# A change to a kernel

A Trainium2 kernel in raw Bass for eight cores. Each change is traced through the code before it is run; then its result is given, and at the end why.

## The inputs

From the reference program:

~~~python
kernel_name = 'mk_decoder_postln_d2_seqx_r8_5637a0'
~~~

The reference program's inputs, by name, type and shape, before any split over the cores:

~~~text
x: float32 [32, 64, 128]
ctx_1024: float32 [32, 64, 128]
mask_BxS2_bf1: bool [32, 64]
L0_attn_Wq: float32 [128, 128]
L0_attn_bq: float32 [128]
L0_attn_Wk: float32 [128, 128]
L0_attn_bk: float32 [128]
L0_attn_Wv: float32 [128, 128]
L0_attn_bv: float32 [128]
L0_xattn_Wq: float32 [128, 128]
L0_xattn_bq: float32 [128]
L0_xattn_Wk: float32 [128, 128]
L0_xattn_bk: float32 [128]
L0_xattn_Wv: float32 [128, 128]
L0_xattn_bv: float32 [128]
L0_xattn_Wo: float32 [128, 128]
L0_xattn_bo: float32 [128]
L0_ffn_Wq: float32 [128, 128]
L0_ffn_bq: float32 [128]
L0_ffn_Wk: float32 [128, 128]
L0_ffn_bk: float32 [128]
L0_ffn_Wv: float32 [128, 128]
L0_ffn_bv: float32 [128]
L0_ffn_Wo: float32 [128, 128]
L0_ffn_bo: float32 [128]
L0_ffn_Wg: float32 [128, 8]
L0_ffn_bg: float32 [8]
L0_ffn_W1: float32 [8, 128, 512]
L0_ffn_b1: float32 [8, 512]
L0_ffn_W2: float32 [8, 512, 128]
L0_ffn_b2: float32 [8, 128]
L1_attn_w_qkv: float32 [128, 384]
L1_attn_b_qkv: float32 [384]
L1_attn_w_out: float32 [128, 128]
L1_attn_b_out: float32 [128]
L1_xattn_Wq: float32 [128, 128]
L1_xattn_bq: float32 [128]
L1_xattn_Wk: float32 [128, 128]
L1_xattn_bk: float32 [128]
L1_xattn_Wv: float32 [128, 128]
L1_xattn_bv: float32 [128]
L1_xattn_Wo: float32 [128, 128]
L1_xattn_bo: float32 [128]
L1_xattn_g0: float32 [128]
L1_xattn_b0: float32 [128]
L1_xattn_g1: float32 [128]
L1_xattn_b1: float32 [128]
L1_ffn_router_w: float32 [8, 128]
L1_ffn_w_gate: float32 [8, 256, 128]
L1_ffn_w_up: float32 [8, 256, 128]
L1_ffn_w_down: float32 [8, 128, 256]
~~~

## The kernel

This version passes the check below. Parts that the changes do not touch are left out, as marked.

~~~python
from contextlib import ExitStack
import concourse.bass as bass
from concourse import mybir
F32 = mybir.dt.float32
F16 = mybir.dt.float16
BF16 = mybir.dt.bfloat16
U8 = mybir.dt.uint8
ALU = mybir.AluOpType
ACT = mybir.ActivationFunctionType
AX = mybir.AxisListType.X
P = 128
D = 128
SEQ = 64
BATCH = 32
CORES = 8
CORE_SEQS = BATCH // CORES
TOKENS = CORE_SEQS * SEQ
TILES = TOKENS // P
PAIR = P // SEQ
HEADS = 16
HD = D // HEADS
GROUPS = 4
GH = HEADS // GROUPS
HALF = HEADS // 2 * SEQ
VW = HD + 1
E = 8
D0 = 512 // P
F1 = 256 // P
INNER = (D0, F1)
BANK = 512
RING = 4
HIDDEN = 6
BIASES, BIASED = 8, 3
LAG = 4
EPS = 1e-5
MHA_SCALE = float(HD) ** -0.5
ONE_SCALE = float(D) ** -0.5
ROPE_SCALE = 0.125
MASKED = -1e8
ATT = [["0q", "0k", "0v", "row 0v"],
# ... lines 41 to 44 left out
def att_width(name):
    return E if "gate" in name else D
W_OF = {}
W_PARTS = [0]
# ... lines 49 to 54 left out
W_ATT = W_PARTS[-1]
# ... lines 56 to 60 left out
W_MIX = W_DN1 + E * F1 * D
LOAD, PART = 2048, 512
COLS = ["0q", "0k", "0q partner", "0k partner", "m0k", "m2k", "m0q", "1q", "1k", "m1q", "m1k", "m2q", "m0v", "m1v"]
C_OF = {name: n for n, name in enumerate(COLS)}
C_B1 = len(COLS)
N_COLS = C_B1 + E * D0
K_ID, K_ROPE, K_BLOCK, K_GROUP = 0, P, P + SEQ, P + SEQ + GH
K_SIGN = K_GROUP + GROUPS
K_IOTA = K_SIGN + 1
K_ROPE_Q = K_IOTA + E
N_CONST = K_ROPE_Q + SEQ
H_X, H_CONST = 0, TOKENS
H_COLS = H_CONST + N_CONST
N_HEAD = H_COLS + N_COLS
CLOCK = {"start": (5, 0), "x0T": (1, 1), "v0": (2, 2), "o0": (1, 1), "v2ctx": (3, 3), "xT": (1, 1), "q": (1, 1), "m0.o": (0, 2),
# ... lines 76 to 78 left out
    def __init__(self, sem, steps, inc=1):
        self.sem, self.steps, self.inc, self.given = sem, list(steps), inc, 0
        self.value = {x: (n + 1) * inc for n, x in enumerate(self.steps)}
        assert len(self.value) == len(self.steps)
    def after(self, step):
        return self.sem, self.value[step]
    def done(self, step):
        assert self.steps[self.given] == step, (self.steps[self.given], step)
        self.given += 1
        return self.sem, self.inc
def tensor_steps():
    first = ["x0T", "qk0", "v0", "ctxT", "s0", "kctx", "pT0", "o0", "v2ctx"]
    heads = {m: [f"m{m}.xT", f"m{m}.q", f"m{m}.s0", f"m{m}.s1", f"m{m}.pT0", f"m{m}.pT1", f"m{m}.o", f"m{m}.oT", f"m{m}.w"]
             for m in range(3)}
    heads[1].insert(2, "m1.kv")
    heads[2].insert(2, "m2.qt")
    second = ["x2T", "qk1", "v1", "s1", "pT1", "o1", "w1", "zT", "g0", "gT", "gb"]
    return first + heads[0] + second + heads[1] + heads[2] + ["x6T", "g1"]
def q_by_scalar(m, i):
    return m == 1 or i == 1
def pt1_by_scalar(m, i):
    return m == 2 or i == 0
def scalar_steps(i):
    first = ["x0T", "ctxT", "p0", "k2", "pT0"]
    heads = {m: [f"m{m}.xT"] + [f"m{m}.q"] * q_by_scalar(m, i) + [f"m{m}.p0"] + ([f"m{m}.p1", f"m{m}.pt0"] if i else [f"m{m}.pt0", f"m{m}.p1"]) + [f"m{m}.pt1"] * pt1_by_scalar(m, i)
             + [f"m{m}.oT"] for m in range(3)}
    norm = {n: [f"{n}.ln", f"{n}.rstd"] for n in ("l0", "l1", "l2", "l3")}
    second = ["x2T", "q1", "p1", "pT1", "o1", "zT", "z16", "g0", "gT"]
    return (first + norm["l0"] + heads[0] + norm["l1"] + second + norm["l2"] + heads[1] + norm["l3"] + heads[2]
            + ["gelu", "x16", "x6T"])
def vector_steps(i):
    def norm(n, pool=False, affine=False):
        return [f"{n}.stats", f"{n}.var"] + [f"{n}.ve"] * pool + [f"{n}.a"] * affine + [n]
    first = ["q0", "k0", "v0", "nm0", "k0ctx", "vctx", "rec0", "y0"]
    heads = {m: [f"m{m}.q"] * (not q_by_scalar(m, i)) + ["m1.kbd", "m1.v"] * (m == 1) + ["m2.qt"] * (m == 2)
             + [f"m{m}.mx0", f"m{m}.sc0", f"m{m}.mx1", f"m{m}.sc1"] + [f"m{m}.pt1"] * (not pt1_by_scalar(m, i))
             + [f"m{m}.den", f"m{m}.o"] + ["m2.oq"] * (m == 2) for m in range(3)}
    second = ["k1", "v1", "xb", "nm1", "rec1", "z", "z16", "gnm", "grec", "gates0", "yx", "yb"]
    return (first + norm("l0") + ["v2ctx"] + heads[0] + norm("l1") + second + norm("l2") + heads[1] + norm("l3")
            + heads[2] + norm("la", True, True) + ["m2.shift", "m2.y"] + norm("lb", True, True) + norm("l4", True)
            + ["x16"] + norm("l5", True))
def pool_steps():
    return ["k0", "k2", "la", "lb", "l4", "l5"]
def build(nc, t):
    ctx = ExitStack()
    with ctx:
        def sb(name, shape, dt=F32):
            return ctx.enter_context(nc.sbuf_tensor(name, shape, dt))
        def sem(name):
            return ctx.enter_context(nc.semaphore(name))
# ... lines 129 to 138 left out
        idle = sb("idle", [P, BANK], F16)
        kmask8 = sb("kmask8", [P, TOKENS], U8)
        kmask = sb("kmask", [P, TILES, P])
        ctx_low = sb("ctx_low", [P, TILES, P])
# ... lines 143 to 165 left out
        rden = sb("rden", [P, TILES, HEADS])
        sm = sb("sm", [P, TILES, 4])
        stats = sb("stats", [P, TILES, 6])
        mv = sb("mv", [P, TILES, 2])
        ve = sb("ve", [P, TILES, 1])
        rstd = sb("rstd", [P, TILES, 1])
        ge = sb("ge", [P, TILES, E])
        gates = sb("gates", [P, 2, TILES, E])
        gatesT = sb("gatesT", [E, TILES, P])
        gw = sb("gw", [P, 12, TILES, E])
        gm = sb("gm", [P, 8, TILES])
        x16 = sb("x16", [P, 2, 2, TOKENS], F16)
        h32 = sb("h32", [P, HIDDEN, TOKENS])
        h16 = sb("h16", [P, HIDDEN, 2, TOKENS], F16)
        banks = {x: [ctx.enter_context(nc.psum_tensor(f"bank_{x}{i}", [P, BANK], F32)) for i in range(TILES)] for x in "abcx"}
        head_in, ctx_in = sem("head_in"), sem("ctx_in")
        watt_in = [sem(f"watt_in{n}") for n in range(len(W_PARTS) - 1)]
        mask_in, b2_in, stored = sem("mask_in"), sem("b2_in"), sem("stored")
        loads = [0, 2, 1, 3] + list(range(W_GA1 // LOAD, W_MIX // LOAD))
        parts = [x for e in range(E) for x in (W_UP0 // PART + e, W_DN0 // PART + e)] + list(range(W_GA1 // PART, W_MIX // PART))
        wmix32_in = [sem(f"wmix32_in{n}") for n in loads]
        wmix_hi_in = [sem(f"wmix_hi_in{n}") for n in loads]
        filled, rotated, masked, idle_filled = sem("filled"), sem("rotated"), sem("masked"), sem("idle_filled")
        wmix_lo = Signal(sem("wmix_lo"), parts)
        pe_did = [Signal(sem(f"tensor_did{i}"), tensor_steps()) for i in range(TILES)]
        act_did = [Signal(sem(f"scalar_did{i}"), scalar_steps(i)) for i in range(TILES)]
        dve_did = [Signal(sem(f"vector_did{i}"), vector_steps(i)) for i in range(TILES)]
        pool_did = [Signal(sem(f"pool_did{i}"), pool_steps()) for i in range(TILES)]
        chunks = [(f, n) for f in range(2) for n in range(E * INNER[f])]
        experts = [(f, e) for f in range(2) for e in range(E)]
        by_vector = [(0, n) for n in range(0, E * D0, 2)] + [(1, n) for n in range(E * F1)]
        lo_by_vector = [(0, n) for n in range(3, E * D0, 4)]
        up_full = Signal(sem("up_full"), chunks)
        silu_done = Signal(sem("silu_done"), [c for c in chunks if c[0]])
        h32_by_vector = Signal(sem("hidden_by_vector"), by_vector)
        h32_by_scalar = Signal(sem("hidden_by_scalar"), [c for c in chunks if c not in by_vector])
        hi_done = Signal(sem("hidden_hi"), chunks)
        lo_by_v = Signal(sem("hidden_lo_by_vector"), lo_by_vector)
        lo_by_pool = Signal(sem("hidden_lo_by_pool"), [c for c in chunks if c not in lo_by_vector])
        h_used = Signal(sem("hidden_used"), [(f, n) for f, n in chunks if (n + 1) % INNER[f]])
        y_full = Signal(sem("y_full"), experts)
        y_read = Signal(sem("y_read"), experts)
        gate_link = Signal(sem("gate_link"), range(22))
        gate_tanh = sem("gate_tanh")
        block = ctx.enter_context(nc.Block())
        def h32_after(c):
            return (h32_by_vector if c in h32_by_vector.value else h32_by_scalar).after(c)
        def lo_after(c):
            return (lo_by_v if c in lo_by_v.value else lo_by_pool).after(c)
        def used_after(c):
            f, n = c
            return h_used.after(c) if c in h_used.value else y_full.after((f, n // INNER[f]))
        def lockstep(chain):
            live = [chain(i) for i in range(TILES)]
            while live:
                live = [c for c in live if next(c, "ended") != "ended"]
        xs = head[:, H_X:H_X + TOKENS].rearrange("p (t d) -> p t d", t=TILES)
        kc = head[:, H_CONST:H_CONST + N_CONST]
        cols = head[:, H_COLS:H_COLS + N_COLS]
        def weight(name):
            return watt[:, W_OF[name]:W_OF[name] + att_width(name)]
        def parity(ap, u):
            return ap.rearrange("p (j u i) -> p u j i", u=2, i=HD)[:, u]
        def row(name):
            return weight("row " + name)
        def col(name):
            return cols[:, C_OF[name]:C_OF[name] + 1]
        def at_bank(x, i, a=0, n=P):
            return banks[x][i][:, a:a + n]
        def scores(i, hb):
            return banks["ab"[hb]][i][:].rearrange("p (h k) -> p h k", k=SEQ)
        def attended(i):
            return at_bank("b", i, 0, HEADS * VW).rearrange("p (h w) -> p h w", h=HEADS)
        def up_bank(n):
            return banks["ab"[n % 2]][n % RING // 2]
        def y_bank(e):
            return banks["x"][e % 2][:, 0:TOKENS]
        def by_seq(ap):
            return ap.rearrange("p (s k) -> p s k", s=PAIR)
        def blocks(ap):
            return ap.unsqueeze(1).broadcast_to([P, GH, P])
# ... lines 247 to 264 left out
        def _(pe):
            mm = nc.tensor.matmul
            def transpose(out, src, n=P):
                return nc.tensor.transpose(out, src, kc[0:n, K_ID:K_ID + n])
            def prod3(out, left, right, first=True, last=True, check=False):
                mm(out, left(0), right(0), start=first, stop=False, skip_group_check=check)
                mm(out, left(0), right(1), start=False, stop=False, skip_group_check=check)
                return mm(out, left(1), right(0), start=False, stop=last, skip_group_check=check)
            def keep_clock(step, i, x="a"):
                for _ in range(CLOCK[step][i]):
                    mm(banks[x][i][:], idle[:, 0:P], idle[:], start=True, stop=True)
            def project(out, name, src):
                return mm(out, weight(name), src, start=True, stop=True)
            def with_bias(out, name):
                mm(out, first_row[:], row(name), start=True, stop=False)
            def project_tokens(out, src, name):
                return mm(out, src, weight(name), start=True, stop=True)
            def values_of(out, name, src):
                for b in range(PAIR):
                    for u in range(2):
                        last = mm(out[64 * u:64 * u + 64, b * 64:(b + 1) * 64], src[:, b * SEQ:(b + 1) * SEQ], parity(weight(name), u),
                                  start=True, stop=True)
                return last
            def single(i, a):
                pe.wait_ge(*act_did[i].after("x2T" if a else "x0T"))
                if a == 0:
                    pe.wait_ge(rotated, 1)
# ... lines 292 to 339 left out
            def mha(i, m, normed):
# ... lines 341 to 360 left out
                yield
                pe.wait_ge(*(act_did if q_by_scalar(m, i) else dve_did)[i].after(f"m{m}.q"))
                pe.wait_ge(*(dve_did[i].after("m1.kbd") if m == 1 else pool_did[i].after(f"k{m}")))
                for g in range(GROUPS):
                    for b in range(PAIR):
# ... lines 366 to 371 left out
                def transposed(hb):
                    pe.wait_ge(*act_did[i].after(f"m{m}.p{hb}"))
                    for j in range(4):
                        last = transpose(at_bank("ca"[hb], i, j * P), probs[:, i, hb, j * P:(j + 1) * P])
                    last.then_inc(*pe_did[i].done(f"m{m}.pT{hb}"))
                def attend(hb):
                    pe.wait_ge(*(dve_did if hb and not pt1_by_scalar(m, i) else act_did)[i].after(f"m{m}.pt{hb}"))
                    for j in range(4):
                        for b in range(PAIR):
                            last = mm(at_bank("b", i, (4 * hb + j) * 2 * VW, 2 * VW)[64 * b:64 * b + 64], pt[:, i, hb, j * P + b * SEQ:j * P + (b + 1) * SEQ],
                                      vpad[m][:, i, b, 4 * hb + j].rearrange("p u w -> p (u w)"), start=True, stop=True)
                    if hb == 1:
                        last.then_inc(*pe_did[i].done(f"m{m}.o"))
                        keep_clock(f"m{m}.o", i)
# ... lines 386 to 401 left out
                yield
                pe.wait_ge(*dve_did[i].after("la" if m == 2 else f"m{m}.o"))
                transpose(at_bank("c", i), zs[:, i] if m == 2 else os_[:, i].rearrange("p h d -> p (h d)")).then_inc(*pe_did[i].done(f"m{m}.oT"))
                keep_clock("oT", i)
                if m < 2:
# ... lines 407 to 437 left out
            def gate_biases(i):
                pe.wait_ge(*dve_did[i].after("gates0"))
                transpose(at_bank("c", i, 3 * P)[0:E], gates[:, 0, i]).then_inc(*pe_did[i].done("gT"))
                yield
            def add_gate_biases(i):
                pe.wait_ge(*act_did[i].after("gT"))
                pe.wait_ge(b2_in, 16)
                mm(at_bank("c", i), gatesT[:, i], b2[:], start=True, stop=True).then_inc(*pe_did[i].done("gb"))
                yield
            def before_mixture1(i):
                pe.wait_ge(watt_in[3], 16)
                yield from mha(i, 1, "l2")
                yield from mha(i, 2, "l3")
                if i == 0:
                    for step in ("m2.y", "lb"):
                        pe.wait_ge(*dve_did[i].after(step))
                        keep_clock(step, i)
                pe.wait_ge(*dve_did[i].after("l4"))
                transpose(at_bank("x", i), xs[:, i]).then_inc(*pe_did[i].done("x6T"))
                keep_clock("x6T", i)
                yield
            def gate_scores(i):
                pe.wait_ge(*act_did[i].after("x6T"))
                mm(at_bank("c", i, P, E), xT[:, i], weight("gate 1"), start=True, stop=True).then_inc(*pe_did[i].done("g1"))
                yield
            def mixture(f):
                inner, total = INNER[f], E * INNER[f]
                down = (W_DN0, W_DN1)[f]
                for i in range(TILES):
                    pe.wait_ge(*dve_did[i].after(("z16", "x16")[f]))
                if f:
                    lockstep(gate_scores)
                for n in range(total + LAG):
                    if n < total:
                        if n >= RING:
                            if f:
                                pe.wait_ge(*h32_by_vector.after((1, n - RING)))
                            else:
                                pe.wait_ge(*hi_done.after((0, n - RING)))
                                pe.wait_ge(*h32_after((0, n - RING)))
                        ups = (W_GA1, W_UP1) if f else (W_UP0,)
                        for k, first in enumerate(ups):
                            at = first + n * D
                            pe.wait_ge(*wmix_lo.after(at // PART))
                            last = prod3(up_bank(n)[:, k * TOKENS:(k + 1) * TOKENS], lambda h: wmix[:, h, at:at + D], lambda h: x16[:, f, h])
                        last.then_inc(*up_full.done((f, n)))
                    if f == 0 and n == BIASES:
                        lockstep(gate_biases)
                    if f == 0 and n == BIASES + 2:
                        lockstep(add_gate_biases)
                    if n >= LAG:
                        c = n - LAG
                        e = c // inner
                        if c % inner == 0 and e >= 2:
                            pe.wait_ge(*y_read.after((f, e - 2)))
                        at = down + c * D
                        pe.wait_ge(*wmix_lo.after(at // PART))
                        pe.wait_ge(*lo_after((f, c)))
                        for i in range(TILES):
                            last = prod3(y_bank(e)[:, i * P:(i + 1) * P], lambda h: h16[:, c % HIDDEN, h, i * P:(i + 1) * P], lambda h: wmix[:, h, at:at + D],
                                         first=c % inner == 0 and i == 0, last=c % inner == inner - 1, check=True)
                        if c % inner == inner - 1:
                            last.then_inc(*y_full.done((f, e)))
                            if f == 0 and e == E - 1:
                                for i in range(TILES):
                                    keep_clock("y", i)
                        else:
                            last.then_inc(*h_used.done((f, c)))
            lockstep(before_mixture0)
            mixture(0)
# ... lines 508 to 510 left out
        def _(act):
            go = nc.scalar.activation
            def copied(i, step, dst, src):
                act.wait_ge(*pe_did[i].after(step))
                go(dst, src, ACT.Copy).then_inc(*act_did[i].done(step))
            def norm(i, name):
                act.wait_ge(*dve_did[i].after(f"{name}.var"))
                go(ve[:, i], mv[:, i, 1:2], ACT.Ln, bias=eps[:]).then_inc(*act_did[i].done(f"{name}.ln"))
                act.wait_ge(*act_did[i].after(f"{name}.ln"))
                go(rstd[:, i], ve[:, i], ACT.Exp, scale=-0.5).then_inc(*act_did[i].done(f"{name}.rstd"))
                yield
            def softmax(i, a):
                act.wait_ge(*dve_did[i].after(f"nm{a}"))
                go(p1[:, i], at_bank("x", i, 3 * P, SEQ), ACT.Exp, bias=sm[:, i, 1:2],
                   accum_out=sm[:, i, 2:3]).then_inc(*act_did[i].done(f"p{a}"))
                yield
                if a == 0:
                    act.wait_ge(*pe_did[i].after("kctx"))
                    go(k2T[:, i], at_bank("c", i, P), ACT.Identity, bias=col("m2k")).then_inc(*act_did[i].done("k2"))
                copied(i, f"pT{a}", p1T[:, i], at_bank("a", i, 2 * P)[0:SEQ])
                yield
            def mha(i, m):
                copied(i, f"m{m}.xT", xT[:, i], at_bank("x", i))
                yield
                if q_by_scalar(m, i):
                    act.wait_ge(*pe_did[i].after(f"m{m}.q"))
                    for g in range(GROUPS):
                        at = slice(32 * g, 32 * g + 32)
                        last = go(qz[at, i, g], at_bank("x", i, P)[at], ACT.Identity, bias=col(f"m{m}q")[at])
                    last.then_inc(*act_did[i].done(f"m{m}.q"))
                yield
                def exp(hb):
                    act.wait_ge(*dve_did[i].after(f"m{m}.sc{hb}"))
                    go(probs[:, i, hb], probs[:, i, hb], ACT.Exp, scale=MHA_SCALE).then_inc(*act_did[i].done(f"m{m}.p{hb}"))
                exp(0)
                if i:
                    exp(1)
                    yield
                act.wait_ge(*pe_did[i].after(f"m{m}.pT0"))
                go(pt[:, i, 0], banks["c"][i][:], ACT.Copy).then_inc(*act_did[i].done(f"m{m}.pt0"))
                if i == 0:
                    exp(1)
                yield
                if pt1_by_scalar(m, i):
                    act.wait_ge(*pe_did[i].after(f"m{m}.pT1"))
                    go(pt[:, i, 1], banks["a"][i][:], ACT.Copy).then_inc(*act_did[i].done(f"m{m}.pt1"))
                    if m == 2 and i == TILES - 1:
                        nc.scalar.preload_act_table_set("gelu_and_others")
# ... lines 559 to 561 left out
                if m < 2:
                    act.wait_ge(*pe_did[i].after(f"m{m}.oT"))
                    go(oT[:, i], at_bank("c", i), ACT.Identity, bias=col(f"m{m}v")).then_inc(*act_did[i].done(f"m{m}.oT"))
                    yield
                else:
                    copied(i, f"m{m}.oT", oT[:, i], at_bank("c", i))
            def before_mixture0(i):
# ... lines 569 to 572 left out
                yield from softmax(i, 0)
                act.wait_ge(filled, 3)
                yield from norm(i, "l0")
                yield from mha(i, 0)
                yield from norm(i, "l1")
                copied(i, "x2T", xT[:, i], at_bank("x", i))
                yield
                act.wait_ge(*pe_did[i].after("qk1"))
                act.wait_ge(rotated, 3)
                go(qT[:, i], at_bank("x", i, P), ACT.Identity, bias=col("1q"), scale=ONE_SCALE).then_inc(*act_did[i].done("q1"))
                yield
                yield from softmax(i, 1)
                copied(i, "o1", oT[:, i], at_bank("x", i))
                yield
                copied(i, "zT", xT[:, i], at_bank("x", i))
                go(x16[:, 0, 0, i * P:(i + 1) * P], at_bank("x", i), ACT.Copy).then_inc(*act_did[i].done("z16"))
                yield
                act.wait_ge(*dve_did[i].after("gnm"))
                go(ge[:, i], at_bank("c", i, P, E), ACT.Exp, bias=sm[:, i, 1:2], accum_out=sm[:, i, 2:3]).then_inc(*act_did[i].done("g0"))
                yield
            def gate_biases(i):
                copied(i, "gT", gatesT[:, i], at_bank("c", i, 3 * P)[0:E])
                yield
            def before_mixture1(i):
                yield from norm(i, "l2")
                yield from mha(i, 1)
                yield from norm(i, "l3")
                yield from mha(i, 2)
                act.wait_ge(*pe_did[i].after("m2.w"))
                go(ys[:, i], at_bank("x", i, 2 * P), ACT.Gelu).then_inc(*act_did[i].done("gelu"))
                if i == TILES - 1:
                    nc.scalar.preload_act_table_set("silu_and_others")
                yield
                act.wait_ge(*pe_did[i].after("x6T"))
                go(x16[:, 1, 0, i * P:(i + 1) * P], at_bank("x", i), ACT.Copy).then_inc(*act_did[i].done("x16"))
                yield
                act.wait_ge(*dve_did[i].after("x16"))
                copied(i, "x6T", xT[:, i], at_bank("x", i))
                yield
            def mixture0():
                for n in range(E * D0):
                    c = (0, n)
                    bias = cols[:, C_B1 + n:C_B1 + n + 1]
                    act.wait_ge(*up_full.after(c))
                    if n >= HIDDEN:
                        act.wait_ge(*used_after((0, n - HIDDEN)))
                    go(h16[:, n % HIDDEN, 0], up_bank(n)[:, 0:TOKENS], ACT.Relu, bias=bias).then_inc(*hi_done.done(c))
                    if c in h32_by_scalar.value:
                        if n >= HIDDEN:
                            act.wait_ge(*lo_after((0, n - HIDDEN)))
                        go(h32[:, n % HIDDEN], up_bank(n)[:, 0:TOKENS], ACT.Relu, bias=bias).then_inc(*h32_by_scalar.done(c))
                    if n == BIASES:
                        lockstep(gate_biases)
            def mixture1():
                for n in range(E * F1 + 1):
                    if n < E * F1:
                        c = (1, n)
                        act.wait_ge(*up_full.after(c))
                        if n >= HIDDEN:
                            act.wait_ge(*lo_after((1, n - HIDDEN)))
                        go(h32[:, n % HIDDEN], up_bank(n)[:, 0:TOKENS], ACT.Silu).then_inc(*silu_done.done(c))
                    if n == 3:
                        act.wait_ge(*gate_link.after(12))
                        go(gw[:, 2:4], gw[:, 0:2], ACT.Tanh, scale=0.5).then_inc(gate_tanh, 1)
                    if n >= 1:
                        c = (1, n - 1)
                        act.wait_ge(*h32_by_vector.after(c))
                        if n - 1 >= HIDDEN:
                            act.wait_ge(*used_after((1, n - 1 - HIDDEN)))
                        go(h16[:, (n - 1) % HIDDEN, 0], h32[:, (n - 1) % HIDDEN], ACT.Copy).then_inc(*hi_done.done(c))
            def weights(n):
                at = slice(W_PARTS[n], W_PARTS[n + 1])
                act.dma_start(watt[:, at], t["watt"][:, at]).then_inc(watt_in[n], 16)
            weights(0)
            nc.scalar.preload_act_table_set("natural_log_exp_and_others")
            act.dma_start(kmask8[:], t["mask"]).then_inc(mask_in, 16)
            weights(2)
            weights(3)
            act.wait_ge(head_in, 16)
            lockstep(before_mixture0)
            mixture0()
# ... lines 654 to 656 left out
        def _(dve):
            v = nc.vector
            tt, stt = v.tensor_tensor, v.scalar_tensor_tensor
            def norm_stats(i, name, src):
                v.bn_stats(stats[:, i], src).then_inc(*dve_did[i].done(f"{name}.stats"))
                dve.wait_ge(*dve_did[i].after(f"{name}.stats"))
                v.bn_aggr(mv[:, i], stats[:, i]).then_inc(*dve_did[i].done(f"{name}.var"))
            def norm(i, name, src, pool=False, gain=None, shift=None, dst=None):
                dst = xs[:, i] if dst is None else dst
                norm_stats(i, name, src)
                if pool:
                    dve.wait_ge(*dve_did[i].after(f"{name}.var"))
                    v.tensor_scalar(ve[:, i], mv[:, i, 1:2], EPS, None, ALU.add).then_inc(*dve_did[i].done(f"{name}.ve"))
                if gain is not None:
                    dve.wait_ge(*dve_did[i].after(f"{name}.var"))
                    stt(zs[:, i], src, mv[:, i, 0:1], gain, ALU.subtract, ALU.mult).then_inc(*dve_did[i].done(f"{name}.a"))
                yield
                dve.wait_ge(*(pool_did[i].after(name) if pool else act_did[i].after(f"{name}.rstd")))
                if gain is None:
                    last = v.tensor_scalar(dst, src, mv[:, i, 0:1], rstd[:, i], ALU.subtract, ALU.mult)
                else:
                    dve.wait_ge(*dve_did[i].after(f"{name}.a"))
                    last = stt(dst, zs[:, i], rstd[:, i], shift, ALU.mult, ALU.add)
                last.then_inc(*dve_did[i].done(name))
                yield
            def place_values(i, m, src, step):
                for u in range(2):
                    at = slice(64 * u, 64 * u + 64)
                    last = v.tensor_copy(vpad[m][at, i, :, :, u, 0:HD], src[at].rearrange("p (b j d) -> p b j d", b=PAIR, d=HD))
                last.then_inc(*dve_did[i].done(step))
            def single(i, a):
                dve.wait_ge(*pe_did[i].after(f"qk{a}"))
                if a == 0:
                    for n, (x, dst) in enumerate((("q", qT), ("k", kT))):
                        rope = kc[:, (K_ROPE_Q, K_ROPE)[n]:(K_ROPE_Q, K_ROPE)[n] + SEQ].unsqueeze(1).broadcast_to([P, PAIR, SEQ])
                        stt(by_seq(dst[:, i]), by_seq(at_bank("xc"[n], i, (P, 0)[n])), col(f"0{x}"), rope, ALU.add, ALU.mult).then_inc(*dve_did[i].done(f"{x}0"))
                else:
                    v.tensor_scalar(kT[:, i], at_bank("c", i), col("1k"), None, ALU.add).then_inc(*dve_did[i].done("k1"))
                dve.wait_ge(*pe_did[i].after(f"v{a}"))
                tt(v1[:, i], at_bank("a", i, 0, PAIR * D)[0:SEQ].rearrange("p (b d) -> p b d", b=PAIR), row(f"{a}v")[0:SEQ].unsqueeze(1).broadcast_to([SEQ, PAIR, D]),
                   ALU.add).then_inc(*dve_did[i].done(f"v{a}"))
                if a:
                    tt(zs[:, i], xs[:, i], row("1o"), ALU.add).then_inc(*dve_did[i].done("xb"))
                yield
                dve.wait_ge(*pe_did[i].after(f"s{a}"))
# ... lines 702 to 711 left out
            def mask():
                seqs = (lambda ap: ap.rearrange("p t (s k) -> p (t s) k", s=PAIR))
                dve.wait_ge(mask_in, 16)
                v.tensor_copy(kmask[:].rearrange("p t k -> p (t k)"), kmask8[:]).then_inc(masked, 1)
                dve.wait_ge(masked, 1)
                v.reduce_max(seq_any[:], seqs(kmask[:]), AX).then_inc(masked, 1)
                dve.wait_ge(masked, 2)
                tt(seqs(ctx_low[:]), seqs(kmask[:]), seq_any[:].unsqueeze(2).broadcast_to([P, TILES * PAIR, SEQ]), ALU.subtract).then_inc(masked, 1)
                dve.wait_ge(masked, 3)
                v.tensor_scalar(amask[:], ctx_low[:], -MASKED / MHA_SCALE, None, ALU.mult).then_inc(masked, 1)
            def context(i):
                dve.wait_ge(masked, 4)
                dve.wait_ge(*pe_did[i].after("kctx"))
                stt(k0T[:, i], at_bank("b", i, P), col("m0k"), kmask[:, i], ALU.add, ALU.mult).then_inc(*dve_did[i].done("k0ctx"))
                dve.wait_ge(filled, 3)
                place_values(i, 0, at_bank("b", i, 2 * P), "vctx")
                yield
            def mha(i, m):
# ... lines 730 to 736 left out
                if m == 2:
                    dve.wait_ge(*pe_did[i].after("m2.qt"))
                    dve.wait_ge(rotated, 4)
                    tt(qt[:, i], at_bank("c", i), row("m2q"), ALU.add).then_inc(*dve_did[i].done("m2.qt"))
                yield
                for hb in range(2):
# ... lines 743 to 745 left out
                    tt(probs[:, i, hb].rearrange("p (h k) -> p h k", k=SEQ), scores(i, hb),
                       mx[:, i, hb].unsqueeze(2).broadcast_to([P, HEADS // 2, SEQ]), ALU.subtract).then_inc(*dve_did[i].done(f"m{m}.sc{hb}"))
                yield
                if not pt1_by_scalar(m, i):
# ... lines 750 to 755 left out
                dve.wait_ge(*dve_did[i].after(f"m{m}.den"))
                tt(os_[:, i], attended(i)[:, :, 0:HD], rden[:, i].unsqueeze(2).broadcast_to([P, HEADS, HD]), ALU.mult).then_inc(*dve_did[i].done(f"m{m}.o"))
                yield
            def residual(i, m, name):
                dve.wait_ge(*pe_did[i].after(f"m{m}.w"))
                yield from norm(i, name, at_bank("x", i, 2 * P))
            def before_mixture0(i):
# ... lines 763 to 777 left out
                at = slice(i * P, (i + 1) * P)
                tt(x16[:, 0, 1, at], at_bank("x", i), x16[:, 0, 0, at], ALU.subtract).then_inc(*dve_did[i].done("z16"))
                yield
                dve.wait_ge(*pe_did[i].after("g0"))
                v.reduce_max(sm[:, i, 1:2], at_bank("c", i, P, E), AX, negate=True).then_inc(*dve_did[i].done("gnm"))
                yield
            def gates0(i):
                dve.wait_ge(*act_did[i].after("g0"))
                v.reciprocal(sm[:, i, 3:4], sm[:, i, 2:3]).then_inc(*dve_did[i].done("grec"))
                dve.wait_ge(*dve_did[i].after("grec"))
                v.tensor_scalar(gates[:, 0, i], ge[:, i], sm[:, i, 3:4], None, ALU.mult).then_inc(*dve_did[i].done("gates0"))
                yield
            def residuals(i):
                tt(ys[:, i], zs[:, i], xs[:, i], ALU.add).then_inc(*dve_did[i].done("yx"))
                yield
            def add_biases(i):
                dve.wait_ge(*pe_did[i].after("gb"))
                dve.wait_ge(*y_read.after((0, BIASED - 1)))
                tt(ys[:, i], ys[:, i], at_bank("c", i), ALU.add).then_inc(*dve_did[i].done("yb"))
                yield
            def weigh(f, e):
                dve.wait_ge(*y_full.after((f, e)))
                if e == 0:
                    if f == 0:
                        for i in range(TILES):
                            dve.wait_ge(*dve_did[i].after("yx"))
                    else:
                        dve.wait_ge(*gate_link.after(21))
                else:
                    dve.wait_ge(*y_read.after((f, e - 1)))
                    if f == 0 and e == BIASED:
                        for i in range(TILES):
                            dve.wait_ge(*dve_did[i].after("yb"))
                for i in range(TILES):
                    src = xs if f and e == 0 else ys
                    dst = at_bank("c", i, 2 * P) if f == 0 and e == E - 1 else ys[:, i]
                    last = stt(dst, y_bank(e)[:, i * P:(i + 1) * P], gates[:, f, i, e:e + 1], src[:, i], ALU.mult, ALU.add)
                last.then_inc(*y_read.done((f, e)))
            def mixture0():
                inner = D0
                for n in range(E * D0 + LAG):
                    c = (0, n)
                    if n == 3:
                        lockstep(residuals)
                    if c in h32_by_vector.value:
                        bias = cols[:, C_B1 + n:C_B1 + n + 1]
                        dve.wait_ge(*hi_done.after(c))
                        if n >= HIDDEN:
                            dve.wait_ge(*lo_after((0, n - HIDDEN)))
                        v.tensor_scalar(h32[:, n % HIDDEN], up_bank(n)[:, 0:TOKENS], bias, 0.0, ALU.add, ALU.max).then_inc(*h32_by_vector.done(c))
                    if c in lo_by_v.value:
                        dve.wait_ge(*hi_done.after(c))
                        dve.wait_ge(*h32_after(c))
                        tt(h16[:, n % HIDDEN, 1], h32[:, n % HIDDEN], h16[:, n % HIDDEN, 0], ALU.subtract).then_inc(*lo_by_v.done(c))
                    if n >= LAG and (n - LAG) % inner == inner - 1:
                        weigh(0, (n - LAG) // inner)
                        if (n - LAG) // inner == BIASED - 1:
                            lockstep(add_biases)
            def gates1():
                t1, t2, one1, one2, lg, ab, k1, k2, masked, tmp = (gw[:, n] for n in (0, 1, 4, 5, 6, 7, 8, 9, 10, 11))
                tanhs, kept = gw[:, 2:4], gw[:, 8:10]
                m1, m2, c1, c2, r1, r2 = (gm[:, n] for n in (0, 1, 2, 3, 6, 7))
                iota = kc[:, K_IOTA:K_IOTA + E].unsqueeze(1).broadcast_to([P, TILES, E])
                def spread(ap):
                    return ap.unsqueeze(2).broadcast_to([P, TILES, E])
                def first_of(vals, top, c, onehot, n):
                    tt(onehot, vals, spread(top), ALU.is_equal).then_inc(*gate_link.done(n))
                    dve.wait_ge(*gate_link.after(n))
                    stt(tmp, onehot, -float(E), iota, ALU.mult, ALU.add).then_inc(*gate_link.done(n + 1))
                    dve.wait_ge(*gate_link.after(n + 1))
                    yield
                    v.tensor_reduce(c, tmp, AX, ALU.min).then_inc(*gate_link.done(n + 2))
                    dve.wait_ge(*gate_link.after(n + 2))
                    tt(onehot, tmp, spread(c), ALU.is_equal).then_inc(*gate_link.done(n + 3))
                    dve.wait_ge(*gate_link.after(n + 3))
                    yield
                for i in range(TILES):
                    dve.wait_ge(*pe_did[i].after("g1"))
                    last = v.tensor_copy(lg[:, i], at_bank("c", i, P, E))
                last.then_inc(*gate_link.done(0))
                dve.wait_ge(*gate_link.after(0))
                v.reduce_max(m1, lg, AX)
                stt(ab, lg, -1.0, lg, ALU.mult, ALU.max).then_inc(*gate_link.done(1))
                dve.wait_ge(*gate_link.after(1))
                yield
                yield from first_of(lg, m1, c1, one1, 2)
                tt(t1, lg, spread(m1), ALU.subtract)
                stt(masked, one1, -1e30, lg, ALU.mult, ALU.add).then_inc(*gate_link.done(6))
                dve.wait_ge(*gate_link.after(6))
                v.reduce_max(m2, masked, AX)
                tt(k1, ab, spread(m1), ALU.max).then_inc(*gate_link.done(7))
                dve.wait_ge(*gate_link.after(7))
                yield
                yield from first_of(masked, m2, c2, one2, 8)
                tt(t2, masked, spread(m2), ALU.subtract)
                tt(k2, ab, spread(m2), ALU.max).then_inc(*gate_link.done(12))
                dve.wait_ge(*gate_link.after(12))
                stt(k1, k1, -0.02, t1, ALU.mult, ALU.is_le)
# ... lines 876 to 883 left out
                v.reciprocal(gw[:, 10:12], gw[:, 10:12])
                tt(kept, kept, tanhs, ALU.mult).then_inc(*gate_link.done(15))
                dve.wait_ge(*gate_link.after(15))
                yield
                tt(kept, kept, gw[:, 10:12], ALU.mult).then_inc(*gate_link.done(16))
                dve.wait_ge(*gate_link.after(16))
                yield
# ... lines 891 to 895 left out
                yield
                tt(one1, one1, spread(r1), ALU.mult).then_inc(*gate_link.done(19))
                tt(one2, one2, spread(r2), ALU.mult).then_inc(*gate_link.done(20))
                dve.wait_ge(*gate_link.after(20))
                tt(gates[:, 1], one1, one2, ALU.add).then_inc(*gate_link.done(21))
                yield
            def mixture1():
                inner = F1
                gating = gates1()
                for _ in range(3):
                    next(gating)
                for n in range(E * F1 + LAG):
                    if n < E * F1:
                        c = (1, n)
                        dve.wait_ge(*silu_done.after(c))
                        tt(h32[:, n % HIDDEN], up_bank(n)[:, TOKENS:2 * TOKENS], h32[:, n % HIDDEN], ALU.mult).then_inc(*h32_by_vector.done(c))
                    for _ in range({0: 3, 1: 1, 3: 3, 4: 9}.get(n, 0)):
                        next(gating, None)
                    if n >= LAG and (n - LAG) % inner == inner - 1:
                        weigh(1, (n - LAG) // inner)
            def before_mixture1(i):
                if i == 0:
                    dve.wait_ge(watt_in[3], 16)
                    tt(row("m2q"), row("m2q"), row("m2v"), ALU.add).then_inc(rotated, 1)
                dve.wait_ge(*y_read.after((0, E - 1)))
                yield from norm(i, "l2", at_bank("c", i, 2 * P))
# ... lines 922 to 925 left out
                dve.wait_ge(*dve_did[i].after("m2.o"))
                tt(flat, flat, qt[:, i], ALU.add).then_inc(*dve_did[i].done("m2.oq"))
                dve.wait_ge(*dve_did[i].after("m2.oq"))
                yield from norm(i, "la", flat, pool=True, gain=row("g0"), shift=row("b0"), dst=zs[:, i])
                if i == 0:
                    yield
                tt(cs[:, i], xs[:, i], row("b1"), ALU.add).then_inc(*dve_did[i].done("m2.shift"))
                dve.wait_ge(*act_did[i].after("gelu"))
                tt(ys[:, i], ys[:, i], zs[:, i], ALU.add).then_inc(*dve_did[i].done("m2.y"))
                dve.wait_ge(*dve_did[i].after("m2.y"))
                yield from norm(i, "lb", ys[:, i], pool=True, gain=row("g1"), shift=cs[:, i], dst=ys[:, i])
                dve.wait_ge(*dve_did[i].after("lb"))
                yield from norm(i, "l4", ys[:, i], pool=True)
                dve.wait_ge(*act_did[i].after("x16"))
                at = slice(i * P, (i + 1) * P)
                tt(x16[:, 1, 1, at], at_bank("x", i), x16[:, 1, 0, at], ALU.subtract).then_inc(*dve_did[i].done("x16"))
                yield
            def leave(i):
                dve.wait_ge(*y_read.after((1, E - 1)))
                yield from norm(i, "l5", ys[:, i], pool=True)
            v.memset(idle[:], 0.0).then_inc(idle_filled, 1)
            dve.wait_ge(head_in, 16)
            at, partner = C_OF["0q"], C_OF["0q partner"]
            dve.wait_ge(watt_in[0], 16)
            old, new = (ap.rearrange("p (c two) -> p two c", two=2) for ap in (watt[:, 0:2 * D], rot[:]))
            tt(new[:, 0], old[:, 0], old[:, 1], ALU.subtract)
            tt(new[:, 1], old[:, 1], old[:, 0], ALU.add).then_inc(rotated, 1)
            stt(cols[:, at:at + 2], cols[:, partner:partner + 2], kc[:, K_SIGN:K_SIGN + 1], cols[:, at:at + 2], ALU.mult, ALU.add).then_inc(rotated, 1)
            v.tensor_scalar(col("1q"), col("1q"), ONE_SCALE, None, ALU.mult).then_inc(rotated, 1)
            dve.wait_ge(rotated, 3)
            lockstep(before_mixture0)
            lockstep(gates0)
            mixture0()
            lockstep(before_mixture1)
            mixture1()
            lockstep(leave)
        @block.gpsimd
        def _(pool):
            g = nc.gpsimd
            def split(n):
                at = slice(n * PART, (n + 1) * PART)
                pool.wait_ge(wmix32_in[n * PART // LOAD], 16)
                pool.wait_ge(wmix_hi_in[n * PART // LOAD], 16)
                g.tensor_tensor(wmix[:, 1, at], wmix32[:, at], wmix[:, 0, at], ALU.subtract).then_inc(*wmix_lo.done(n))
            def key_blocks(i, m):
                pool.wait_ge(*(act_did[i].after("k2") if m else dve_did[i].after("k0ctx")))
                g.tensor_tensor(kbd[m][:, i], blocks((k2T if m else k0T)[:, i]), block_mask, ALU.mult).then_inc(*pool_did[i].done(f"k{m}"))
            def power(i, name):
                pool.wait_ge(*dve_did[i].after(f"{name}.ve"))
                g.tensor_tensor(rstd[:, i], ve[:, i], half[:], ALU.pow).then_inc(*pool_did[i].done(name))
            def lo(f, n):
                c = (f, n)
                pool.wait_ge(*hi_done.after(c))
                pool.wait_ge(*h32_after(c))
                g.tensor_tensor(h16[:, n % HIDDEN, 1], h32[:, n % HIDDEN], h16[:, n % HIDDEN, 0], ALU.subtract).then_inc(*lo_by_pool.done(c))
            def load_hi(n):
                pool.dma_start(wmix[:, 0, n * LOAD:(n + 1) * LOAD], t["wmix"][:, n * LOAD:(n + 1) * LOAD]).then_inc(wmix_hi_in[n], 16)
            for m in range(3):
                g.memset(vpad[m][:].rearrange("p t b j u w -> p (t b j u w)"), 0.0)
            g.memset(qz[:].rearrange("p t g k -> p (t g k)"), 0.0)
            g.memset(eps[:], EPS)
            g.memset(half[:], -0.5)
            g.memset(first_row[:], 0.0)
            g.memset(first_row16[:], 0.0).then_inc(filled, 1)
            pool.wait_ge(filled, 1)
            for u in range(2):
                for m in range(3):
                    last = g.memset(vpad[m][64 * u:64 * u + 64, :, :, :, u, HD], 1.0)
                if u:
                    g.memset(first_row[0:1, :], 1.0)
                    last = g.memset(first_row16[0:1, :], 1.0)
                last.then_inc(filled, 1)
                pool.wait_ge(filled, u + 2)
            pool.wait_ge(head_in, 16)
            pool.wait_ge(watt_in[2], 16)
            first = W_GA1 // LOAD
            for n in loads[:first]:
                load_hi(n)
            for i in range(TILES):
                key_blocks(i, 0)
            for n in loads[first:]:
                load_hi(n)
            early = W_GA1 // PART
            for n in parts[:early]:
                split(n)
            for n in range(E * D0):
                if (0, n) in lo_by_pool.value:
                    lo(0, n)
# ... lines 1014 to 1017 left out
            for name in ("la", "lb", "l4"):
                for i in range(TILES):
                    power(i, name)
            for n in range(E * F1):
                lo(1, n)
            for i in range(TILES):
# ... lines 1024 to 1027 left out
def _arrays(inputs):
# ... lines 1029 to 1031 left out
    proj = {"0q": f["L0_attn_Wq"].T, "0k": f["L0_attn_Wk"].T, "0v": f["L0_attn_Wv"].T,
            "m1q": qkv[:, 0:D], "m1k": qkv[:, D:2 * D], "m1v": qkv[:, 2 * D:], "m1o": f["L1_attn_w_out"]}
    bias = {"0q": f["L0_attn_bq"], "0k": f["L0_attn_bk"], "0v": f["L0_attn_bv"],
            "m1q": bqkv[0:D], "m1k": bqkv[D:2 * D], "m1v": bqkv[2 * D:], "m1o": f["L1_attn_b_out"]}
    for x in "qkvo":
        proj[f"1{x}"], bias[f"1{x}"] = f[f"L0_ffn_W{x}"], f[f"L0_ffn_b{x}"]
        proj[f"m0{x}"], bias[f"m0{x}"] = f[f"L0_xattn_W{x}"].T, f[f"L0_xattn_b{x}"]
        proj[f"m2{x}"], bias[f"m2{x}"] = f[f"L1_xattn_W{x}"], f[f"L1_xattn_b{x}"]
    for x in ("g0", "b0", "g1", "b1"):
        bias[x] = f[f"L1_xattn_{x}"]
    partner = np.arange(D) ^ 1
    bias["0q partner"], bias["0k partner"] = bias["0q"][partner], bias["0k"][partner]
    bias["gate"] = f["L0_ffn_bg"]
    proj["gate 0"], proj["gate 1"] = f["L0_ffn_Wg"], f["L1_ffn_router_w"].T
    def att(name):
        return np.broadcast_to(bias[name[4:]][None], (P, att_width(name))) if name.startswith("row ") else proj[name]
    watt = np.concatenate([att(name) for part in ATT for name in part], axis=1)
    wmix = np.concatenate([
# ... lines 1050 to 1055 left out
    cols = np.concatenate([np.stack([bias[x] for x in COLS], 1), f["L0_ffn_b1"].reshape(E * D0, P).T], axis=1)
# ... lines 1057 to 1071 left out
    def by_tile(a):
        return a.reshape(TILES, P, D).transpose(1, 0, 2).reshape(P, TOKENS)
# ... lines 1074 to 1079 left out
def kernel(**inputs):
    import numpy as np
    import concourse.bacc as bacc
    from concourse.bass_utils import run_bass_kernel_spmd
    nc = bacc.Bacc("TRN2", target_bir_lowering=False, num_devices=CORES)
    cores = [{"in_" + name: np.ascontiguousarray(a) for name, a in core.items()} for core in _arrays(inputs)]
    t = {name[3:]: nc.dram_tensor(name, a.shape, mybir.dt.from_np(a.dtype), kind="ExternalInput").ap() for name, a in cores[0].items()}
    t["out"] = nc.dram_tensor("out", (TOKENS, D), F32, kind="ExternalOutput").ap()
    build(nc, t)
    r = run_bass_kernel_spmd(nc, cores, core_ids=list(range(CORES)))
    return np.concatenate([core["out"].reshape(CORE_SEQS, SEQ, D) for core in r.results], axis=0)
~~~

## The check

Each version is built for the chip and then run in the instruction-level simulator with its race detector on. The run must end, and the outputs must be finite and agree with the reference within bounds. A version can fail by a data race, a semaphore race, a deadlock, NaN or inf, wrong values, a read of memory that it has not written, or a refusal by the build. The simulator fills memory that was never written with NaN and refuses most reads of bytes that still belong to an earlier tile. The race detector takes semaphore waits and drains, with what follows from them, as order. Queue order serves between TensorE's matmuls and transposes, except in the row-tile case below; on another engine it does not order a compute instruction's write after an earlier compute instruction's read, whatever the distance. It also counts as data races, when nothing orders them, two engines on one PSUM bank and 32-partition quadrant, reads included; two matmuls from different row tiles of one tiling mode into one bank and quadrant; and two Pool instructions in which different Q7 cores both read or both write the same 16 partitions, the cores being counted from each operand's start partition. A wait on an engine's compute instruction covers its earlier compute instructions. Most reads of SBUF or PSUM bytes last written under another tensor's name are refused, padding included.

## Change 1, to the kernel above

~~~diff
--- before.py
+++ after.py
@@ -193,8 +193,8 @@
         pool_did = [Signal(sem(f"pool_did{i}"), pool_steps()) for i in range(TILES)]
         chunks = [(f, n) for f in range(2) for n in range(E * INNER[f])]
         experts = [(f, e) for f in range(2) for e in range(E)]
-        by_vector = [(0, n) for n in range(0, E * D0, 2)] + [(1, n) for n in range(E * F1)]
-        lo_by_vector = [(0, n) for n in range(3, E * D0, 4)]
+        by_vector = [(0, n) for n in range(E * D0) if n % 4 != 1] + [(1, n) for n in range(E * F1)]
+        lo_by_vector = [(0, n) for n in range(5, E * D0, 8)]
         up_full = Signal(sem("up_full"), chunks)
         silu_done = Signal(sem("silu_done"), [c for c in chunks if c[0]])
         h32_by_vector = Signal(sem("hidden_by_vector"), by_vector)
@@ -470,11 +470,7 @@
                 for n in range(total + LAG):
                     if n < total:
                         if n >= RING:
-                            if f:
-                                pe.wait_ge(*h32_by_vector.after((1, n - RING)))
-                            else:
-                                pe.wait_ge(*hi_done.after((0, n - RING)))
-                                pe.wait_ge(*h32_after((0, n - RING)))
+                            pe.wait_ge(*h32_after((f, n - RING)))
                         ups = (W_GA1, W_UP1) if f else (W_UP0,)
                         for k, first in enumerate(ups):
                             at = first + n * D
@@ -610,17 +606,19 @@
                 copied(i, "x6T", xT[:, i], at_bank("x", i))
                 yield
             def mixture0():
-                for n in range(E * D0):
+                for n in range(E * D0 + 1):
                     c = (0, n)
-                    bias = cols[:, C_B1 + n:C_B1 + n + 1]
-                    act.wait_ge(*up_full.after(c))
-                    if n >= HIDDEN:
-                        act.wait_ge(*used_after((0, n - HIDDEN)))
-                    go(h16[:, n % HIDDEN, 0], up_bank(n)[:, 0:TOKENS], ACT.Relu, bias=bias).then_inc(*hi_done.done(c))
                     if c in h32_by_scalar.value:
+                        act.wait_ge(*up_full.after(c))
                         if n >= HIDDEN:
                             act.wait_ge(*lo_after((0, n - HIDDEN)))
-                        go(h32[:, n % HIDDEN], up_bank(n)[:, 0:TOKENS], ACT.Relu, bias=bias).then_inc(*h32_by_scalar.done(c))
+                        go(h32[:, n % HIDDEN], up_bank(n)[:, 0:TOKENS], ACT.Relu, bias=cols[:, C_B1 + n:C_B1 + n + 1]).then_inc(*h32_by_scalar.done(c))
+                    if n >= 1:
+                        c = (0, n - 1)
+                        act.wait_ge(*h32_after(c))
+                        if n - 1 >= HIDDEN:
+                            act.wait_ge(*used_after((0, n - 1 - HIDDEN)))
+                        go(h16[:, (n - 1) % HIDDEN, 0], h32[:, (n - 1) % HIDDEN], ACT.Copy).then_inc(*hi_done.done(c))
                     if n == BIASES:
                         lockstep(gate_biases)
             def mixture1():
@@ -821,14 +819,14 @@
                         lockstep(residuals)
                     if c in h32_by_vector.value:
                         bias = cols[:, C_B1 + n:C_B1 + n + 1]
-                        dve.wait_ge(*hi_done.after(c))
+                        dve.wait_ge(*up_full.after(c))
                         if n >= HIDDEN:
                             dve.wait_ge(*lo_after((0, n - HIDDEN)))
                         v.tensor_scalar(h32[:, n % HIDDEN], up_bank(n)[:, 0:TOKENS], bias, 0.0, ALU.add, ALU.max).then_inc(*h32_by_vector.done(c))
+                    c = (0, n - 2)
                     if c in lo_by_v.value:
                         dve.wait_ge(*hi_done.after(c))
-                        dve.wait_ge(*h32_after(c))
-                        tt(h16[:, n % HIDDEN, 1], h32[:, n % HIDDEN], h16[:, n % HIDDEN, 0], ALU.subtract).then_inc(*lo_by_v.done(c))
+                        tt(h16[:, (n - 2) % HIDDEN, 1], h32[:, (n - 2) % HIDDEN], h16[:, (n - 2) % HIDDEN, 0], ALU.subtract).then_inc(*lo_by_v.done(c))
                     if n >= LAG and (n - LAG) % inner == inner - 1:
                         weigh(0, (n - LAG) // inner)
                         if (n - LAG) // inner == BIASED - 1:
@@ -976,7 +974,6 @@
             def lo(f, n):
                 c = (f, n)
                 pool.wait_ge(*hi_done.after(c))
-                pool.wait_ge(*h32_after(c))
                 g.tensor_tensor(h16[:, n % HIDDEN, 1], h32[:, n % HIDDEN], h16[:, n % HIDDEN, 0], ALU.subtract).then_inc(*lo_by_pool.done(c))
             def load_hi(n):
                 pool.dma_start(wmix[:, 0, n * LOAD:(n + 1) * LOAD], t["wmix"][:, n * LOAD:(n + 1) * LOAD]).then_inc(wmix_hi_in[n], 16)
~~~

### Trace

1. The hunks in order.
 - Lists: `by_vector` for f=0 becomes every n with `n % 4 != 1`. `lo_by_vector` becomes 5, 13, 21, 29. The steps of `h32_by_vector`, `h32_by_scalar`, `lo_by_v` and `lo_by_pool` follow.
 - Tensor engine: the reuse wait on `up_bank(n)` becomes `h32_after((f, n - RING))` alone.
 - Scalar `mixture0`: 33 trips. It writes `h32` for n%4==1 from PSUM, then writes `h16[..., 0]` of chunk n-1 from `h32` in SBUF.
 - Vector `mixture0`: `h32` waits on `up_full`, not `hi_done`. The low half comes two trips late.
 - Pool `lo`: the `h32_after` wait goes.

2. Signal counts. `done` asserts that steps arrive in list order.
 - Vector h32: 0, 2, 3, 4, 6, 7, 8, ..., 31 is 24 steps, then 16 for f=1. The loop gives them ascending.
 - Scalar h32: 1, 5, ..., 29, 8 steps. At n=32, `(0, 32)` is in no list, and the bias slice stands inside the `if`.
 - Hi: n=1 gives chunk 0 and n=32 gives chunk 31, so 32 steps, followed by the f=1 steps.
 - `lo_by_v`: chunk 5 at n=7, 13 at 15, 21 at 23, 29 at 31. Negative n-2 is in no list. Pool takes the other 28 through `if (0, n) in lo_by_pool.value`.
 Each signal still has one incrementing engine, so no foreign increment can satisfy a wait.

3. Are PSUM banks safe with one wait less? `up_bank`: n%4 = 0 is a0, 1 is b0, 2 is a1, 3 is b1. In mixture 0 each chunk now has one PSUM reader: scalar on b0, vector on the other three. The old hi read of the bank is gone, because hi reads `h32[:, (n - 1) % HIDDEN]`.
 Write 5 into b0 waits for `h32_by_scalar` 1, the sole reader of chunk 1. Write 4 into a0 waits for vector h32 of 0. Write 31 into b1 waits for vector h32 of 27. For f=1, `(1, n)` is always in `by_vector`, so the wait is the former one, and the vector multiply follows `silu_done`. Two engines never read one bank for the same chunk.

4. Does h32 get its data before it is read? Vector waits `up_full.after(c)` and writes. Scalar hi waits `h32_after(c)`, including its own semaphore for scalar chunks, and that closes the same-engine read after write. Pool `lo` dropped `h32_after`, but waits `hi_done`, whose instruction was issued after scalar had waited on that h32. The order carries through. The vector lo of 5 reads an h32 written by scalar: `hi_done` 5 followed scalar's wait on `h32_by_scalar` 5, so the same link holds.

5. Is slot n%6 of h32 reused too soon, now that scalar hi reads it as well? Writing 6 waits `lo_after((0, 0))`. Lo 0 itself waited `hi_done` 0, so both the hi read and the lo read have finished. Writing 11 (vector) waits lo 5, which is vector's own semaphore, incremented at n=7. Writing 9 (scalar) waits lo 3, by pool. Writing 31 waits lo 25 by pool. All three readers are covered.

6. h16 slots. Hi of chunk n-1 is guarded by `if n - 1 >= HIDDEN` and `used_after((0, n - 1 - HIDDEN))`. At n=7 hi 6 waits for use of 0; at n=32 hi 31 waits for use of 25. The matmuls of that older chunk waited on `lo_after`, so the older lo's read of the high half is also finished. The new low half waits for `hi_done`, hence inherits the release of its own slot, even when pool wrote the older chunk and vector writes the newer.

7. Can the engines lock? First trips: tensor writes 0..3 freely. Vector h32 0; scalar h32 1, then hi 0; pool lo 0. Tensor trip 4 needs h32 0, then lo 0 for the product. Scalar at n=5 needs `up_full` 5, thus tensor trip 4 and lo 0, before hi 4. Hi 0 was issued at n=1, so no circle.
 Vector at n=7: h32 7 needs `up_full` 7 and lo 1. Tensor trips 4 to 6 need lo 0..2. Then lo 5 needs hi 5, from scalar trip 6. Scalar trip 5 needs nothing beyond tensor trip 5. Then `weigh(0, 0)` needs product 3 in tensor trip 7, with lo 3. Tensor trip 9 needs lo 5, already issued by vector.

8. Gate insertion. Scalar at n=8 issues hi 7, then waits for `gT`. Tensor gives it in trip 8 after up 8 (needs h32 4), before product 4. Hi 7 needs h32 7 by vector and use of 1, given in tensor trip 5. Tensor trip 10 waits for scalar's `gT` copy after up 10 (needs h32 6) and products 4 and 5. Vector `add_biases` at n=15 comes later. No wait points forward in a circle.

9. Middle and last trips. Scalar n=13: `up_full` 13 needs tensor trip 12 with product 8 and `y_read` 0, given by vector at n=7; lo 7 is pool's. Scalar n=14, hi 13, needs use of 7, which is `y_full` 1 in tensor trip 11. Vector n=15 then takes lo 13, and `weigh` 2 needs product 11.
 At n=31 vector lo 29 needs hi 29 from scalar trip 30 and use of 23, in tensor trip 27. Tensor trip 32 starts expert 7 and needs `y_read` 5, from vector n=27. Scalar n=32 gives hi 31, pool lo 31, product 31 in tensor trip 35, and vector n=35 takes `weigh` 7. Everything drains. Lines after pool's loop are left out and are not judged.

10. Handover to mixture 1. Every h32 read and bank read of mixture 0 precedes its lo, every lo precedes a product, and `dve.wait_ge(*y_read.after((0, E - 1)))` follows the last product. Scalar's silu of f=1 comes after norms that wait on vector steps. `keep_clock("y", i)` writes a0 and a1 after the last product, so the readers of chunks 28 and 30 are done.

11. Values and legality. Vector computes `max(x + bias, 0)` in fp32. Hi is its fp16 Copy and lo is h32 minus hi, which still sum to h32. The scalar Copy from fp32 SBUF to fp16 SBUF has the form mixture 1 already uses. Pool touches SBUF only, as the Trainium skill's PSUM page requires, and the vector instruction takes one PSUM tensor. The fp16 part is taken from the very h32 it corrects, so accuracy holds.

12. Weighing. No fault was found. The riskiest new access is the scalar hi read of h32 against the rewrite six chunks later. It is closed by `act.wait_ge(*lo_after((0, n - HIDDEN)))`, its vector twin, and pool's `hi_done` wait. The forecast is a pass.

Verdict before the run: it passes the check (chance of passing: 93 in 100).

### Result

The version passed the check. It also gave the right result on a Trainium2 chip.

## Why change 1 passed

A near version failed with a data race:

~~~text
PsumBankConflict: PSUM bank conflict (core 0): DVE READ(bank_a0) and the earlier Activation READ(bank_a0) both use PSUM bank 0, partitions 0-31, and nothing orders them: the earlier instruction is Activation instruction #54 and engine DVE is only synchronized with Activation instructions through #53.
Prior Instruction I-1459 : ACT Activation wait:S[up_full]>=1 out=[dt.float16@h16_set:[[3072, 128], [1, 256]]] in=[dt.float32@bank_a0_set:[[512, 128], [1, 256]], dt.float32@head_set+543:[[575, 128], [1, 1]], 1, 0] func=ActivationFunctionType.Relu  update:S[hidden_hi]++1
[cut]
~~~

From that version to this one (the hunks that bear on the fault; 3 others are left out):

~~~diff
--- before.py
+++ after.py
@@ -611,15 +607,17 @@
                 yield
             def mixture0():
-                for n in range(E * D0):
+                for n in range(E * D0 + 1):
                     c = (0, n)
-                    bias = cols[:, C_B1 + n:C_B1 + n + 1]
-                    act.wait_ge(*up_full.after(c))
-                    if n >= HIDDEN:
-                        act.wait_ge(*used_after((0, n - HIDDEN)))
-                    go(h16[:, n % HIDDEN, 0], up_bank(n)[:, 0:TOKENS], ACT.Relu, bias=bias).then_inc(*hi_done.done(c))
                     if c in h32_by_scalar.value:
+                        act.wait_ge(*up_full.after(c))
                         if n >= HIDDEN:
                             act.wait_ge(*lo_after((0, n - HIDDEN)))
-                        go(h32[:, n % HIDDEN], up_bank(n)[:, 0:TOKENS], ACT.Relu, bias=bias).then_inc(*h32_by_scalar.done(c))
+                        go(h32[:, n % HIDDEN], up_bank(n)[:, 0:TOKENS], ACT.Relu, bias=cols[:, C_B1 + n:C_B1 + n + 1]).then_inc(*h32_by_scalar.done(c))
+                    if n >= 1:
+                        c = (0, n - 1)
+                        act.wait_ge(*h32_after(c))
+                        if n - 1 >= HIDDEN:
+                            act.wait_ge(*used_after((0, n - 1 - HIDDEN)))
+                        go(h16[:, (n - 1) % HIDDEN, 0], h32[:, (n - 1) % HIDDEN], ACT.Copy).then_inc(*hi_done.done(c))
                     if n == BIASES:
                         lockstep(gate_biases)
~~~

The easiest break is a PSUM bank conflict. Vector's h32 now waits for `up_full.after(c)`, and from chunk 6 on for `lo_after((0, n - HIDDEN))`, but not for `hi_done` of its own chunk. Any scalar read of the same `up_bank(n)` could then run beside it. This version has none in mixture 0, because the high half reads SBUF: `go(h16[:, (n - 1) % HIDDEN, 0], h32[:, (n - 1) % HIDDEN], ACT.Copy)`. Each chunk of mixture 0 thus has one PSUM reader, and `h32_after((f, n - RING))` suffices before the bank is rewritten.

The near version kept `go(h16[:, n % HIDDEN, 0], up_bank(n)[:, 0:TOKENS], ACT.Relu, ...)`. The message names an Activation read of `bank_a0`, waiting `S[up_full]>=1`, writing `h16` from its start, bias at `head_set+543`, updating `hidden_hi`. Offset 543 is H_COLS 529 plus C_B1 14, so this is chunk 0, in a0. The other read is Vector's on `bank_a0`, likely the `tensor_scalar` of chunk 0; only Activation is named in full.

The deciding rule is in the message and the PSUM page: two engines on one bank and quadrant need order, two reads included. In the passing kernel above, `dve.wait_ge(*hi_done.after(c))` gave that order.

For the SBUF copies, `act.wait_ge(*h32_after(c))` orders the read and the `lo_after` waits guard the slot.

The trace in hindsight. Step 3 decided it: "The old hi read of the bank is gone". One sentence there is false: "Two engines never read one bank for the same chunk." For f=1 scalar's Silu reads `up_bank(n)[:, 0:TOKENS]` and vector reads `[:, TOKENS:2 * TOKENS]` of the same bank, ordered by `silu_done`; for f=0 the sentence holds. Step 12 ranked the h32 slot reuse as riskiest, while the near version broke on the bank read that step 3 had closed. Step 10 leans on left-out lines for scalar's order into mixture 1 and for whether `CLOCK["y"]` is non-zero. Step 11's "which still sum to h32" holds only up to rounding, because `h16` is F16 and the low half is rounded to it as well. The recounted lists, banks and trips agree. The pass settles the deadlock doubts of steps 7 to 9.

To carry over. When a wait between two engines that read one PSUM bank is replaced by a wait on the producer only, check that just one engine still reads that bank for each chunk, or that another wait orders the two reads.
